# A change to a kernel

A Trainium2 kernel in raw Bass. Each change is traced through the code before it is run; then its result is given, and at the end why.

## The inputs

From the reference program:

~~~python
kernel_name = 'mk_conv_attn_hybrid_d2_conv_nhwc768_r4_7c8586'
~~~

The reference program's inputs, by name, type and shape:

~~~text
x: float32 [16, 16, 16, 192]
L0_conv_W1: float32 [192, 192]
L0_conv_b1: float32 [192]
L1_attn_ln_w: float32 [192]
L1_attn_ln_b: float32 [192]
L1_attn_W_hidden: float32 [768, 192]
L1_attn_b_hidden: float32 [768]
L1_attn_W_qk: float32 [32, 192]
L1_attn_b_qk: float32 [32]
L1_attn_gamma: float32 [2, 32]
L1_attn_beta: float32 [2, 32]
L1_attn_W_out: float32 [192, 384]
L1_attn_b_out: float32 [192]
L1_ffn_Wr: float32 [8, 192]
L1_ffn_Wi: float32 [8, 768, 192]
L1_ffn_bi: float32 [8, 768]
L1_ffn_Wo: float32 [8, 192, 768]
L1_ffn_bo: float32 [8, 192]
~~~

## The kernel

This version passes the check below. Parts that the changes do not touch are left out, as marked.

~~~python
from contextlib import ExitStack
import numpy as np
import concourse.bass as bass
from concourse import mybir
IMAGES, SIDE, D = 16, 16, 192
TOKENS = IMAGES * SIDE * SIDE
SEQ = SIDE * SIDE
P = 128
HALVES = SEQ // P
GROUPS = 32
GC = D // GROUPS
BLOCK = 3
# ... lines 13 to 17 left out
HID = 2 * D
QK = 32
EXPERTS, FF = 8, 768
FCHUNKS = FF // P
KA = P
KB = D - P
BIAS_HI, BIAS_LO = KB, 96
KBB = BIAS_LO + 1
VR = HID + EXPERTS
SLICE = VR + HID
OUT_W = D + EXPERTS
assert 2 * KB == P and BIAS_LO > BIAS_HI
REGION = TOKENS + P
SPARE = EXPERTS * REGION
# ... lines 32 to 46 left out
SCALED = IMAGES - 4
# ... lines 48 to 54 left out
CONST_AT, CONST_W = {}, 0
# ... lines 56 to 61 left out
        lo, _ = CONST_AT[name]
# ... lines 63 to 101 left out
def wait(eng, sem, value):
    if isinstance(value, int) and value <= 0:
        return
    eng.wait_ge(sem, value)
def wait_alone(eng, sem, value, held):
    eng.wait_ge(held, 16)
    eng.wait_ge(sem, value)
class Chain:
    def __init__(self, eng, sem):
        self.eng, self.sem, self.count, self.extra = eng, sem, 0, 0
# ... lines 112 to 114 left out
    def wait(self):
        self.eng.wait_ge(self.sem, self.count + self.extra)
# ... lines 117 to 119 left out
def pipeline(eng, step, first, last, ahead, behind, unroll=1, parity=False, chain=None, per=0, upto=None, skip=0):
# ... lines 121 to 124 left out
    lo, hi = behind + 1 + skip, (n if upto is None else upto) - ahead
# ... lines 126 to 140 left out
def build(nc, x, consts, w1, b1, ln_w, ln_b, w_hid, w_qk, b_hid, b_qk, b_i, gamma, beta, w_out, w_out_t, b_out, b_col, w_r,
# ... lines 142 to 144 left out
    ds = bass.ds
    lists = nc.dram_tensor("lists", (SPARE + TWO, ROW), f32, kind="Internal").ap()
    ctx = ExitStack()
    with ctx:
        def sb(name, shape, dt=f32):
            return ctx.enter_context(nc.sbuf_tensor(name, shape, dt))
        def sem(name):
            return ctx.enter_context(nc.semaphore(name))
        const = sb("const", [P, CONST_W])
        def K(name, rows=P):
            lo, hi = CONST_AT[name]
            return const[0:rows, lo:hi]
        w_o_sb = sb("w_o_sb", [P, EXPERTS, FCHUNKS, D])
        X = sb("X", [P, IMAGES * HALVES, D])
# ... lines 159 to 173 left out
        mixed = conv_only[0:FCH, NKC * D:(NKC + NFC) * D].rearrange("p (k c) -> p k c", c=D)
        stats = sb("stats", [P, HALVES, 6])
        mom = sb("mom", [P, HALVES, 2])
        w_qk_sb = sb("w_qk_sb", [P, 2, QK])
        w_qk_hi = sb("w_qk_hi", [P, 2, QK], f32r)
# ... lines 179 to 189 stand in the diff
        ln_neg = sb("ln_neg", [P, IMAGES * HALVES])
        ln_work = sb("ln_work", [P, IMAGES * HALVES])
        n_scale = sb("n_scale", [P, IMAGES * HALVES])
        n_bias = sb("n_bias", [P, IMAGES * HALVES])
        r_scale = sb("r_scale", [P, IMAGES * HALVES])
        r_bias = sb("r_bias", [P, IMAGES * HALVES])
# ... lines 196 to 199 left out
        nB_bias = sb("nB_bias", [KBB, SEQ], f32r)
        zT, qT, kT = (xc[0:QK, :, :, :].rearrange("p a t c -> p (a t c)")[:, n * SEQ:(n + 1) * SEQ] for n in range(3))
        hT = sb("hT", [P, 2, FCHUNKS, TWO])
        in_hT = hT[:, :, :, :].rearrange("p b f n -> p (b f n)")
        v_sb = in_hT[:, 0:HALVES * HID].rearrange("p (t c) -> p t c", c=HID)
# ... lines 205 to 211 left out
        u_scale = sb("u_scale", [P, HALVES])
        u_bias = sb("u_bias", [P, HALVES])
# ... lines 214 to 220 stand in the diff
        row_b = sb("row_b", [P, HALVES, ROW])
        before_bf = sb("before_bf", [P, P], bf16)
# ... lines 223 to 262 left out
        def late_buffer(width, rows=P):
            at = late_at[0]
            late_at[0] += width
            assert late_at[0] <= LATE * 2 * FF
            return late[0:rows, at:at + width]
        hid_in = late_buffer(2 * SLICE).rearrange("p (k f) -> p k f", k=2)
        b_hi = late_buffer(SLICE, KBB)
# ... lines 270 to 275 stand in the diff
        b_o_sb = sb("b_o_sb", [P, EXPERTS, D])
# ... lines 277 to 285 left out
        ps = ctx.enter_context(nc.psum_tensor("ps", [P, 8, 512], f32))
# ... lines 287 to 291 left out
        ps_z = ps[0:QK, 1, 0:SEQ]
        ps_sim = ps[:, 1, :].rearrange("p (t n) -> p t n", t=HALVES)
        ps_v = ps[:, 2:4, 0:HID]
        ps_vr = ps[:, 2:4, 0:VR]
        ps_av = ps[:, 2:4, :].rearrange("p b (k n) -> p (b k) n", n=SEQ)[:, 0:HID // P, :]
        ps_gate = ps[:, 4:6, :].rearrange("p b (k n) -> p (b k) n", n=SEQ)[:, 0:HID // P, :]
        ps_out = ps[:, 6, 0:HALVES * OUT_W].rearrange("p (t c) -> p t c", c=OUT_W)
# ... lines 299 to 303 left out
        ps_sums = ps[:, 7, prep_at[2]:prep_at[3]].rearrange("p (n e) -> p n e", n=2)
# ... lines 305 to 308 left out
        ld_const, ld_rest, ld_w1, ld_attn, ld_exp = (sem(f"ld_{n}") for n in ("const", "rest", "w1", "attn", "exp"))
        ld_x = [sem(f"ld_x{n}") for n in range(len(X_GROUPS))]
        ld_hid, ld_prep, wide_done, prep_ps, prep_done = (
            sem(n) for n in ("ld_hid", "ld_prep", "wide_done", "prep_ps", "prep_done"))
# ... lines 313 to 317 left out
        ones_set = sem("ones_set")
# ... lines 319 to 324 left out
        mix_ps, mix_done, conv_ps, conv_read = (
            sem(n) for n in ("mix_ps", "mix_done", "conv_ps", "conv_read"))
        scales_done = sem("scales_done")
        normed_done, nT_ps, nT_done, z_ps, z_done, qk_done = (
# ... lines 329 to 337 stand in the diff
            sem(n) for n in ("in_row_done", "prefix_ps", "prefix_read", "diff_done", "tanh_done",
                             "slots_done"))
        ids_a_done, ids_b_done, scattered = sem("ids_a_done"), sem("ids_b_done"), sem("scattered")
        sum_done = sem("sum_done")
# ... lines 342 to 362 left out
        def absent(i, n=IMAGES):
            return isinstance(i, int) and not 0 <= i < n
        def under_conv(i):
            return isinstance(i, int) and i == 0
        def tiles(i):
            return ds(i * HALVES, HALVES)
# ... lines 369 to 372 left out
        def pad_lists(eng, experts, done):
            eng.wait_ge(ends_done, 1)
            for e in experts:
                at = eng.value_load(list_end[0:1, e:e + 1], min_val=e * REGION, max_val=e * REGION + TOKENS)
                eng.dma_start(lists[ds(at, P), :], pad_rows[:, :]).then_inc(done, 16)
        @block.sync
        def _(sp):
            split = CONST_AT["ones"][1]
            sp.dma_start(const[:, 0:split], consts[:, 0:split]).then_inc(ld_const, 16)
            first = 0
            for n, (group, images) in enumerate(zip(ld_x, X_GROUPS)):
                here = slice(first * HALVES, (first + images) * HALVES)
                sp.dma_start(X[:, here, :], x[:, here, :]).then_inc(group, 16)
# ... lines 386 to 388 left out
                if n == 2:
# ... lines 390 to 392 left out
                    sp.dma_start(w_qk_sb[:, :, :], w_qk).then_inc(ld_hid, 16)
# ... lines 394 to 406 stand in the diff
            for e in range(EXPERTS):
# ... lines 408 to 413 left out
            def store(i):
                wait_alone(sp, t2_done, i + 1, ld_const)
                sp.dma_start(ov[:, tiles(i), :], X[:, tiles(i), :]).then_inc(stored, 16)
# ... lines 417 to 421 left out
            def load_tile(j, odd):
                at = sp.value_load(tile_row[0:1, ds(j, 1)], min_val=0, max_val=SPARE)
                n = rows_of(j)
                sp.dma_start(slot_rows[:, odd, 0:n, 0:ROW],
                             lists[ds(at, n * P), :].rearrange("(p t) c -> p t c", t=n)).then_inc(rows_in[odd], 16)
            sp.wait_ge(tiles_done, 2)
            sp.wait_ge(scattered, 16 * 2 * HALVES * (IMAGES - 2))
# ... lines 429 to 431 left out
            def load_next(j, odd):
                wait_alone(sp, sT_ps, j - 1, ld_const)
# ... lines 434 to 440 left out
            sp.wait_ge(scattered, 16 * 2 * HALVES * IMAGES)
# ... lines 442 to 448 left out
        def _(pool):
            chain = Chain(pool, pool_self)
# ... lines 451 to 457 stand in the diff
            chain.link(pool.memset(ln_b_wide, 0.0))
# ... lines 459 to 465 stand in the diff
                    last = pool.tensor_scalar(b_wide[:, k, :], K("ones", KC), b_col_sb[:, k:k + 1], None, ALU.mult)
# ... lines 467 to 477 left out
                chain.link(pool.tensor_copy(before_bf[:, :], K("before")))
                pool.tensor_copy(ones_bf[:, :], K("ones")).then_inc(bf_set, 1)
                pool.wait_ge(bf_set, 1)
            def conv_step(i, odd):
                if isinstance(i, int) and i == IMAGES - 2:
                    set_up_lists()
                if not absent(i + 3):
                    wait(pool, xn_done, i + 2)
                    wait(pool, sq_done, i + 2)
                    wait_alone(pool, gmean_done, i + 4, ld_const)
                    pool.tensor_tensor(grouped(xc[:, 1 - odd, :, :]), grouped(X[:, tiles(i + 3), :]),
                                       over_channels(gmean[:, :]), ALU.subtract).then_inc(xc_done, 1)
                if isinstance(i, int) and i == 0:
                    widen()
                if not absent(i + 2):
                    wait_alone(pool, grs_done, i + 3, ld_const)
                    wait(pool, coef_ps, i + 2)
# ... lines 495 to 497 left out
            def attn_step(i):
                r = i - 1
                if not absent(r):
# ... lines 501 to 511 stand in the diff
                        ids = rows[:, :, ID:ID + 1].bitcast(i32)
                        pool.tensor_tensor(ids, ids, next_ids[:, :].unsqueeze(2), ALU.add).then_inc(ids_done, 1)
                    wait_alone(pool, row_a_done, r + 1, ld_const)
                    pool.tensor_copy(row_b[:, :, DATA:ROW], row_a[:, :, DATA:ROW]).then_inc(row_b_done, 1)
                    wait_alone(pool, ids_a_done, r + 1, ld_const)
                    pool.wait_ge(ids_b_done, r + 1)
                    pool.wait_ge(row_b_done, r + 1)
                    pool.wait_ge(weights_done, r + 1)
                    pool.wait_ge(slots_done, r + 1)
                    for c, rows in enumerate((row_a, row_b)):
                        for t in range(HALVES):
# ... lines 523 to 529 stand in the diff
            def add_rows(j, odd, nth):
                n = rows_of(j)
                pool.wait_ge(y_done[odd], nth)
                wait(pool, added, added_before(j))
                pool.tensor_tensor(y_id[:, odd, 0:n], y_row[:, odd, 0:n], no_offset[:, 0:n],
                                   ALU.add).then_inc(id_done[odd], 1)
                wait_alone(pool, id_done[odd], nth, ld_const)
# ... lines 537 to 548 left out
        def _(act):
            act.dma_start(w1_sb[0:KC, :, :], w1).then_inc(ld_w1, 16)
            act.dma_start(w1_sb[KC:KC + 1, NKC - 1, :], b1).then_inc(ld_w1, 16)
            def normalise(i):
                wait(act, nT_ps, i)
                act.wait_ge(scales_done, 1 if isinstance(i, int) and i <= 2 else 2)
                for t in range(HALVES):
                    at = ds(i * HALVES + t, 1)
                    for dst, src in ((slice(0, D), slice(0, D)), (slice(D, WIDE), slice(KA, D))):
                        last = act.activation(normed[:, t, dst].unsqueeze(1), X[:, at, src], ACT.Identity,
                                              bias=n_bias[:, at], scale=n_scale[:, at])
                last.then_inc(normed_done, 1)
            def weight_high_parts():
# ... lines 562 to 567 left out
                act.activation(w_hi[:, :, HID:VR], hid_in[:, :, HID:VR], ACT.Copy).then_inc(hi_done, 1)
            def bias_high_parts():
                act.wait_ge(parts_done, 1)
                act.wait_ge(prep_ps, 1)
                hi, lo = slice(BIAS_HI, BIAS_HI + 1), slice(BIAS_LO, BIAS_LO + 1)
# ... lines 573 to 578 stand in the diff
                hi, lo = slice(BIAS_HI, BIAS_HI + 1), slice(BIAS_LO, BIAS_LO + 1)
                act.activation(w_lo[hi, 1, VR:SLICE], ps_b_hid[hi, :], ACT.Copy)
                act.activation(b_hi[lo, VR:SLICE].bitcast(f32r), ps_b_hid[lo, :], ACT.Copy).then_inc(bias_hi_done, 1)
            def conv_step(i, odd):
                if not absent(i + 3):
                    act.wait_ge(xc_done, i + 4)
                    wait(act, gsq_in, i + 3)
# ... lines 586 to 595 left out
                if not absent(i + 1):
                    act.wait_ge(coef_ps, i + 2)
                    act.activation(coef[0:KC, :, :], ps_coef, ACT.Copy).then_inc(coef_done, 1)
                if isinstance(i, int) and i == 0:
                    weight_high_parts()
            pipeline(act, conv_step, **CONV)
# ... lines 602 to 616 stand in the diff
                    act.wait_ge(sim_done, i + 1)
                    act.activation(attnT[:, :, :], simT[:, :, :], ACT.Square).then_inc(attn_done, 1)
                if not absent(i):
                    act.wait_ge(gate_ps, i + 1)
                    act.activation(gateT[:, :, :], ps_gate, ACT.Silu).then_inc(gate_done, 1)
                if not absent(i + 1):
# ... lines 623 to 628 stand in the diff
                    act.activation(tanh_d[:, :], diff[:, :], ACT.Tanh, scale=0.5).then_inc(tanh_done, 1)
                    wait_alone(act, u_done, r + 1, ld_const)
                    for t in range(HALVES):
                        at = ds(r * HALVES + t, 1)
# ... lines 633 to 643 stand in the diff
            def moe_step(j, odd):
                if not absent(j + 1, MOE_TILES):
                    if isinstance(j, int) and j + 1 == FIRST_TILES:
                        act.wait_ge(tiles_done, 6)
                    e = act.value_load(tile_expert[0:1, ds(j + 1, 1)], min_val=0, max_val=EXPERTS - 1)
                    wait(act, h_ps, j * (FCHUNKS // 2))
                    for k in range(2):
                        here = slice(k * FF, (k + 1) * FF)
                        act.activation(we_hi[:, 1 - odd, here].unsqueeze(1), we_all[:, ds(e, 1), here],
                                       ACT.Copy).then_inc(we_hi_done, 1)
# ... lines 654 to 663 left out
                if not absent(j + 1, MOE_TILES):
# ... lines 665 to 667 left out
                    act.activation(sB[:, 0:n], ps_sT[:, 1, 0:n], ACT.Copy).then_inc(sT_hi_done, 1)
# ... lines 669 to 672 left out
        def _(dve):
# ... lines 674 to 692 left out
            def weight_low_parts():
# ... lines 694 to 701 left out
                dve.tensor_tensor(w_lo[:, :, HID:VR], hid_in[:, :, HID:VR], w_hi[:, :, HID:VR].bitcast(f32),
                                  ALU.subtract).then_inc(parts_done, 1)
            def bias_low_parts():
                dve.wait_ge(bias_hi_done, 1)
                dve.wait_ge(parts_done, 1)
                hi, lo = slice(BIAS_HI, BIAS_HI + 1), slice(BIAS_LO, BIAS_LO + 1)
                dve.tensor_tensor(w_lo[lo, 1, 0:HID], ps_b_hid[lo, :], b_hi[lo, 0:HID], ALU.subtract)
# ... lines 709 to 714 stand in the diff
            def gate_bias_low():
                dve.wait_ge(bias_hi_done, 2)
                lo = slice(BIAS_LO, BIAS_LO + 1)
                dve.tensor_tensor(w_lo[lo, 1, VR:SLICE], ps_b_hid[lo, :], b_hi[lo, VR:SLICE],
                                  ALU.subtract).then_inc(prep_done, 1)
            def low_parts(i):
                wait_alone(dve, nT_hi_done, i + 1, ld_const)
                dve.tensor_tensor(nA_lo[:, :], ps_nT[:, 0, :], nA_hi.bitcast(f32), ALU.subtract)
                dve.tensor_tensor(nB[KB:P, :], ps_nT[KB:P, 1, :], nB[KB:P, :].bitcast(f32),
                                  ALU.subtract).then_inc(nT_done, 1)
            def conv_step(i, odd):
                if not absent(i + 3):
                    dve.wait_ge(gsum_done, i + 4)
                    wait(dve, xc_done, i + 3)
# ... lines 729 to 731 left out
                if not absent(i - 1):
                    dve.wait_ge(conv_ps, i)
                    dve.tensor_tensor(X[:, tiles(i - 1), :], X[:, tiles(i - 1), :], ps_conv,
                                      ALU.add).then_inc(conv_read, 1)
                if not absent(i + 2):
# ... lines 737 to 739 left out
                    wait(dve, xn_done, i + 2)
# ... lines 741 to 793 left out
            def first_scales(lo, hi):
                mean, var, rs = moments[:, lo:hi, 0], moments[:, lo:hi, 1], rs1[:, lo:hi]
                v, neg, work = ln_var[:, lo:hi], ln_neg[:, lo:hi], ln_work[:, lo:hi]
                dve.tensor_scalar(neg, var, -0.5, -0.5 * LN_EPS, ALU.mult, ALU.add)
                chain.link(dve.tensor_scalar(v, var, LN_EPS, None, ALU.add))
                chain.link(rsqrt(rs, v, neg, work))
                chain.mark(dve.tensor_scalar(r_scale[:, lo:hi], rs, 1.0, None, ALU.add))
                chain.link(dve.tensor_tensor(a_scale[:, lo:hi], v, rs, ALU.mult))
                chain.link(dve.tensor_tensor(a_scale[:, lo:hi], a_scale[:, lo:hi], r_scale[:, lo:hi], ALU.mult))
                dve.scalar_tensor_tensor(r_bias[:, lo:hi], mean, -1.0, rs, ALU.mult, ALU.mult)
            def second_scales(lo, hi):
                mean, var, rs = moments[:, lo:hi, 0], moments[:, lo:hi, 1], rs1[:, lo:hi]
                v, neg, work = ln_var[:, lo:hi], ln_neg[:, lo:hi], ln_work[:, lo:hi]
                ns, nb = n_scale[:, lo:hi], n_bias[:, lo:hi]
                chain.link(dve.tensor_tensor(work, var, rs, ALU.mult))
                chain.link(dve.tensor_tensor(work, work, rs, ALU.mult))
                dve.tensor_scalar(neg, work, -0.5, -0.5 * LN_EPS, ALU.mult, ALU.add)
                chain.link(dve.tensor_scalar(v, work, LN_EPS, None, ALU.add))
                chain.link(dve.tensor_tensor(a_scale[:, lo:hi], a_scale[:, lo:hi], v, ALU.mult))
                chain.link(rsqrt(ns, v, neg, work))
                chain.link(dve.tensor_tensor(a_scale[:, lo:hi], a_scale[:, lo:hi], ns, ALU.mult))
                chain.link(dve.tensor_tensor(ns, ns, rs, ALU.mult))
                dve.scalar_tensor_tensor(nb, mean, -1.0, ns, ALU.mult, ALU.mult).then_inc(scales_done, 1)
            def conv_or_scales(i, odd):
# ... lines 818 to 822 left out
                if isinstance(i, int) and i == SCALED:
                    first_scales(0, SCALED * HALVES)
                if isinstance(i, int) and i == SCALED + 1:
                    second_scales(0, SCALED * HALVES)
# ... lines 827 to 838 stand in the diff
                own = logits[:, :, :].unsqueeze(3).broadcast_to(shape)
                dve.tensor_tensor(above[:, :, :, :], other, own, ALU.is_gt)
                chain.link(dve.tensor_tensor(equal[:, :, :, :], other, own, ALU.is_equal))
                lower = K("lower").rearrange("p (a b) -> p a b", b=EXPERTS).unsqueeze(1).broadcast_to(shape)
                chain.link(dve.tensor_tensor(equal[:, :, :, :], equal[:, :, :, :], lower, ALU.mult))
                chain.link(dve.tensor_tensor(above[:, :, :, :], above[:, :, :, :], equal[:, :, :, :], ALU.add))
                chain.link(dve.tensor_reduce(rank[:, :, :], above[:, :, :, :], AX.X, ALU.add))
# ... lines 846 to 848 left out
                chain.link(last)
# ... lines 850 to 855 stand in the diff
                chain.link(dve.tensor_tensor(picked[:, :, :], chosen[:, :, :], both, ALU.mult))
                chain.link(dve.tensor_reduce(top[:, :, :], picked[:, :, :].rearrange(
                    "p c (t e) -> p c t e", e=EXPERTS), AX.X, ALU.add))
                chain.mark(dve.tensor_tensor(diff[:, :], top[:, 0, :], top[:, 1, :], ALU.subtract))
# ... lines 860 to 864 left out
            def place(r):
                wait_alone(dve, prefix_read, r + 1, ld_const)
                wait(dve, scattered, r * (16 * 2 * HALVES))
# ... lines 868 to 870 left out
                with nc.allow_low_precision(reason="whole numbers below 2**24"):
                    dve.tensor_reduce(slots[:, :, :], picked[:, :, :].rearrange("p c (t e) -> p c t e", e=EXPERTS),
                                      AX.X, ALU.add).then_inc(slots_done, 1)
# ... lines 874 to 877 left out
                last.then_inc(weights_done, 1)
            def make_table(ends, firsts, rows_short, before, per, out_n):
                steps, at = ("tile_rows", "tile_at") if per == P else ("pair_rows", "pair_at")
# ... lines 881 to 897 left out
                dve.tensor_reduce(table[:, out_n, :], table_parts[:, :, :], AX.X, ALU.add).then_inc(table_in, 1)
# ... lines 899 to 903 left out
            def store_table(n, lo, hi, from_lo):
# ... lines 905 to 907 left out
                dve.tensor_scalar(tile_expert[:, lo:hi], ps_table[n][:, P + from_lo:P + from_lo + hi - lo],
                                  float(EXPERTS - 1), None, ALU.min).then_inc(tiles_done, 1)
                dve.wait_ge(tiles_done, 2 * n + 2)
            def first_table():
                make_table(list_earlier[:, :], K("list_base"), TWO - 1, 0, TWO, 0)
# ... lines 913 to 919 stand in the diff
                wait(dve, u_pow_done, r)
# ... lines 921 to 936 stand in the diff
                    last = dve.scalar_tensor_tensor(logits[:, t, :], r_sum, mean_left[:, t:t + 1], both_parts[:, t, :],
                                                    ALU.mult, ALU.add)
                chain.link(last)
            def scale_tokens(r):
                wait_alone(dve, u_pow_done, r + 1, ld_const)
                work = newton[:, 0:HALVES]
                chain.link(dve.tensor_tensor(work, u_neg[:, :], u_pow[:, :], ALU.mult))
                chain.link(dve.tensor_tensor(work, work, u_pow[:, :], ALU.mult))
                wait(dve, row_a_done, r)
                chain.link(dve.scalar_tensor_tensor(u_scale[:, :], work, 1.5, u_pow[:, :], ALU.add, ALU.mult))
                dve.scalar_tensor_tensor(u_bias[:, :], mom[:, :, 0], -1.0, u_scale[:, :],
                                         ALU.mult, ALU.mult).then_inc(u_done, 1)
                wait(dve, tanh_done, r)
                dve.tensor_tensor(diff[:, :], diff[:, :], u_scale[:, :], ALU.mult).then_inc(diff_done, 1)
            def attn_step(i):
                r = i - 1
                if not absent(r):
                    finish_tokens(r)
# ... lines 955 to 969 stand in the diff
                    dve.wait_ge(gate_done, i + 1)
                    for k, (lo, hi) in enumerate(((0, 2), (2, 3))):
                        dve.wait_ge(av_ps, 2 * i + 1 + k)
                        dve.tensor_tensor(gatedT[:, lo:hi, :], ps_av[:, lo:hi, :], gateT[:, lo:hi, :],
                                          ALU.mult).then_inc(gated_done, 1)
# ... lines 975 to 987 stand in the diff
            dve.tensor_copy(list_end[:, :], list_at[:, :]).then_inc(ends_done, 1)
            def moe_step(j, odd):
                if not absent(j + 1, MOE_TILES):
# ... lines 991 to 995 left out
                    for k in range(2):
                        here = slice(k * FF, (k + 1) * FF)
                        wait_alone(dve, we_hi_done, 2 * j + 3 + k, ld_const)
# ... lines 999 to 1001 left out
                if not absent(j + 1, MOE_TILES):
                    n = rows_of(j + 1)
                    wait_alone(dve, sT_hi_done, j + 2, ld_const)
                    dve.tensor_tensor(sA_lo[:, 0:n * P], ps_sT[:, 0, 0:n * P], sA_hi[:, 0:n * P].bitcast(f32),
                                      ALU.subtract)
                    dve.tensor_tensor(sB[KB:P, 0:n * P], ps_sT[KB:P, 1, 0:n * P], sB[KB:P, 0:n * P].bitcast(f32),
                                      ALU.subtract).then_inc(sT_done, 1)
                    dve.tensor_copy(meta[:, ds(j + 1, 1), 0:n, :],
                                    slot_rows[:, 1 - odd, 0:n, ID:WEIGHT + 1].bitcast(i32).unsqueeze(1)).then_inc(meta_done, 1)
# ... lines 1011 to 1014 left out
                if not absent(j - 1, MOE_TILES):
# ... lines 1016 to 1019 left out
                    wait(dve, added, added_before(p - 1))
# ... lines 1021 to 1033 left out
                    store_table(2, PAIRS, MOE_TILES, 0)
            pipeline(dve, moe_step, **MOE, skip=2)
# ... lines 1036 to 1042 stand in the diff
                pe.transpose(dst[:, 0, here], rows[:, 0:KA], K("ident"))
                return pe.transpose(dst[:, 1, here], rows[:, KA:WIDE], K("ident"))
# ... lines 1045 to 1050 left out
            def transpose_normed(i):
                pe.wait_ge(normed_done, i + 1)
# ... lines 1053 to 1056 left out
            def folded_bias(dst, source, bias):
                mm(dst, ln_b_wide[:, 0, :], source[:, 0, :], True, False)
                mm(dst, ln_b_wide[0:KB, 1, :], source[0:KB, 1, :], False, False)
                return mm(dst, K("bias_rows", 1), bias, False, True)
            def prepare_gate():
                pe.wait_ge(prep_done, 1)
                folded_bias(ps_b_hid, hid_in[:, :, VR:SLICE], b_hid_sb[:, VR:SLICE]).then_inc(prep_ps, 1)
# ... lines 1064 to 1070 stand in the diff
                    mm(ps_sums[:, 0, :], K("ones", KC), w_r_sb[:, k, :], k == 0, k == NKC - 1)
                for k in range(NKC):
                    mm(ps_sums[:, 1, :], b_wide[:, k, :], w_r_sb[:, k, :], k == 0, k == NKC - 1)
                for c in range(HID // P):
# ... lines 1075 to 1078 left out
            def conv_step(i, odd):
# ... lines 1080 to 1099 left out
                if not absent(i + 4):
                    pe.wait_ge(gsum_in, i + 5)
                    wait(pe, gmean_done, i + 4)
                    mm(ps_gsum, K("ones"), gsum[:, :]).then_inc(gsum_done, 1)
# ... lines 1104 to 1109 left out
                if not absent(i):
                    pe.wait_ge(mix_done, i + 1)
                    wait(pe, conv_read, i)
                    mm(ps_conv[:, 0, :], K("inv0a", FCH), mixed[:, 0, :], True, False)
                    mm(ps_conv[:, 0, :], K("inv0b", FCH), mixed[:, 1, :], False, True)
                    mm(ps_conv[:, 1, :], K("inv1b", FCH), mixed[:, 1, :], True, False)
                    mm(ps_conv[:, 1, :], K("inv1c", FCH), mixed[:, 2, :], False, True).then_inc(conv_ps, 1)
                if not absent(i + 3):
                    pe.wait_ge(gsq_in, i + 4)
# ... lines 1119 to 1125 stand in the diff
                wA, wB, wA_lo, wB_lo = hi[:, 0, columns], hi[:, 1, columns], lo[:, 0, columns], lo[0:KBB, 1, columns]
                pairs = ((wA, nA_hi[:, at]), (wA, nA_lo[:, at]), (wB, nB[:, at]), (wB_lo, nB_bias[:, at]),
                         (wA_lo, nA_hi[:, at]))
                for n, (w, x_part) in enumerate(pairs):
# ... lines 1130 to 1132 left out
            def z_product(i):
                pe.wait_ge(nT_done, i + 1)
                pe.wait_ge(nB_bias_done, i + 1)
                products(ps_z, w_qk_hi, w_qk_lo, slice(0, QK), False).then_inc(z_ps, 1)
# ... lines 1137 to 1142 left out
            def attn_step(i):
# ... lines 1144 to 1148 left out
                if not absent(i):
                    pe.wait_ge(qk_done, i + 1)
                    for t in range(HALVES):
# ... lines 1152 to 1157 stand in the diff
                if not absent(i + 1) and not under_conv(i + 1):
# ... lines 1159 to 1165 stand in the diff
                    attend(2).then_inc(av_ps, 1)
                if not absent(r):
                    pe.wait_ge(in_row_done, r + 1)
                    wait(pe, prefix_read, r)
                    mm(ps_rows_before, before_bf[:, :], in_row[:, :])
                    mm(ps_rows_all, ones_bf[:, :], in_row[:, :]).then_inc(prefix_ps, 1)
                if not absent(i + 1):
# ... lines 1173 to 1183 stand in the diff
            pipeline(pe, attn_step, **ATTN)
            pe.wait_ge(tiles_done, 2)
            def moe_step(j, odd):
                if not absent(j, MOE_TILES):
# ... lines 1188 to 1191 left out
                    for f in range(FCHUNKS):
                        if f == 3 and not absent(j - 1, MOE_TILES):
                            e = pe.value_load(tile_expert[0:1, ds(j - 1, 1)], min_val=0, max_val=EXPERTS - 1)
                        if f % 2 == 0:
                            wait(pe, h_done, (j - 1) * (FCHUNKS // 2) + f // 2 + 1)
# ... lines 1197 to 1228 left out
def kernel(x, L0_conv_W1, L0_conv_b1, L1_attn_ln_w, L1_attn_ln_b, L1_attn_W_hidden, L1_attn_b_hidden,
# ... lines 1230 to 1253 left out
    arrays = {
        "x": np.ascontiguousarray(np.asarray(x).reshape(ROWS_P, P, D).swapaxes(0, 1)), "consts": shape_constants(),
        "w1": packed(L0_conv_W1, KC), "b1": np.asarray(L0_conv_b1).reshape(1, D),
        "ln_w": columns(L1_attn_ln_w), "ln_b": columns(L1_attn_ln_b),
        "w_hid": w_hid, "w_qk": w_qk, "b_hid": b_hid,
        "b_qk": np.asarray(L1_attn_b_qk).reshape(1, -1), "b_i": np.ascontiguousarray(b_i.T),
# ... lines 1260 to 1266 stand in the diff
    }
    nc = bacc.Bacc("TRN2", target_bir_lowering=False, num_devices=1)
# ... lines 1269 to 1276 left out
~~~

## The check

Each version is built for the chip and then run in the instruction-level simulator with its race detector on. The run must end, and the outputs must be finite and agree with the reference within bounds. A version can fail by a data race, a semaphore race, a deadlock, NaN or inf, wrong values, a read of memory that it has not written, or a refusal by the build. The simulator fills memory that was never written with NaN and refuses most reads of bytes that still belong to an earlier tile.

## Change 1, to the kernel above

~~~diff
--- before.py
+++ after.py
@@ -179,11 +179,12 @@
         w_qk_lo = sb("w_qk_lo", [P, 2, QK], f32r)
         w_out_sb = sb("w_out_sb", [P, HID // P, OUT_W])
         sums = sb("sums", [P, 2, EXPERTS])
-        r_sum, r_bias_out = sums[:, 0, :], sums[:, 1, :]
+        r_sum = sums[:, 0, :]
+        out_bias = sb("out_bias", [KBB, OUT_W], f32r)
+        bias_select = sb("bias_select", [KBB, P], f32r)
         a_scale = sb("a_scale", [P, IMAGES * HALVES])
         ln_sb = sb("ln_sb", [P, 2, 2])
         gb_sb = sb("gb_sb", [QK, 4])
-        b_out_sb = sb("b_out_sb", [P, D])
         w_r_sb = sb("w_r_sb", [KC, NKC, EXPERTS])
         rs1 = sb("rs1", [P, IMAGES * HALVES])
         ln_var = sb("ln_var", [P, IMAGES * HALVES])
@@ -214,7 +215,7 @@
         u_pow = sb("u_pow", [P, HALVES])
         minus_half = sb("minus_half", [P, HALVES])
         next_ids = sb("next_ids", [P, HALVES], i32)
-        from_base = sb("from_base", [P, HALVES, EXPERTS])
+        base_r = sb("base_r", [P, HALVES, EXPERTS])
         both_parts = sb("both_parts", [P, HALVES, EXPERTS])
         mean_left = sb("mean_left", [P, HALVES])
         row_a = sb("row_a", [P, HALVES, ROW])
@@ -270,6 +271,7 @@
         b_hid_sb, b_qk_sb, b_qk_hi = late_buffer(SLICE, 1), late_buffer(QK, 1), late_buffer(QK, KBB)
         w_out_t_sb = late_buffer(NKC * HID, KC).rearrange("p (k f) -> p k f", k=NKC)
         b_col_sb = late_buffer(NKC, KC)
+        out_b, out_b_hi = (sb(n, [KBB, OUT_W]) for n in ("out_b", "out_b_hi"))
         b_wide = late_buffer(NKC * P, KC).rearrange("p (k n) -> p k n", k=NKC)
         ln_b_wide = late_buffer(2 * KBB).rearrange("p (k n) -> p k n", k=2)
         b_i_sb = sb("b_i_sb", [P, EXPERTS * FCHUNKS])
@@ -329,9 +331,9 @@
             sem(n) for n in ("normed_done", "nT_ps", "nT_done", "z_ps", "z_done", "qk_done"))
         v_ps, v_done, sim_ps, sim_done, attn_done, gate_ps, gate_done = (
             sem(n) for n in ("v_ps", "v_done", "sim_ps", "sim_done", "attn_done", "gate_ps", "gate_done"))
-        av_ps, gated_done, out_ps, base_done, t2_done = (
-            sem(n) for n in ("av_ps", "gated_done", "out_ps", "base_done", "t2_done"))
-        weights_done, l1_done, out_read = sem("weights_done"), sem("l1_done"), sem("out_read")
+        av_ps, gated_done, out_ps, t2_done = (
+            sem(n) for n in ("av_ps", "gated_done", "out_ps", "t2_done"))
+        weights_done, out_read = sem("weights_done"), sem("out_read")
         u_var_done, u_pow_done, u_done = sem("u_var_done"), sem("u_pow_done"), sem("u_done")
         row_a_done, row_b_done = sem("row_a_done"), sem("row_b_done")
         in_row_done, prefix_ps, prefix_read, diff_done, tanh_done, slots_done = (
@@ -394,13 +396,14 @@
                     sp.dma_start(w_r_sb[:, :, :], w_r).then_inc(ld_prep, 16)
                     sp.dma_start(w_out_t_sb, w_out_t).then_inc(ld_prep, 16)
                     sp.dma_start(b_col_sb, b_col).then_inc(ld_prep, 16)
+                    for row in (BIAS_HI, BIAS_LO):
+                        sp.dma_start(out_b[row:row + 1, 0:D], b_out).then_inc(ld_prep, 16)
                     sp.dma_start(b_hid_sb, b_hid).then_inc(ld_prep, 16)
                     sp.dma_start(b_qk_sb, b_qk).then_inc(ld_prep, 16)
                     sp.dma_start(w_out_sb[:, :, 0:D], w_out).then_inc(ld_prep, 16)
             sp.dma_start(b_i_sb[:, :], b_i).then_inc(ld_attn, 16)
             sp.dma_start(gb_sb[:, 0:2], gamma).then_inc(ld_attn, 16)
             sp.dma_start(gb_sb[:, 2:4], beta).then_inc(ld_attn, 16)
-            sp.dma_start(b_out_sb[:, :], b_out.partition_broadcast(P)).then_inc(ld_attn, 16)
             sp.dma_start(b_o_sb[:, :, :], b_o.partition_broadcast(P)).then_inc(ld_attn, 16)
             for e in range(EXPERTS - LATE):
                 sp.dma_start(we_all[:, e, :], w_i[:, e, :]).then_inc(ld_wi, 16)
@@ -451,7 +454,11 @@
             last_rows = ((coef[KC:KC + 1, NKC - 1, :], 1.0),
                          (nB_bias[KB:KBB - 1, :].bitcast(f32), 0.0),
                          (nB_bias[BIAS_HI:BIAS_HI + 1, :].bitcast(f32), 1.0),
-                         (nB_bias[BIAS_LO:BIAS_LO + 1, :].bitcast(f32), 1.0))
+                         (nB_bias[BIAS_LO:BIAS_LO + 1, :].bitcast(f32), 1.0),
+                         (out_bias[0:KBB - 1, :].bitcast(f32), 0.0),
+                         (bias_select[0:KBB - 1, :].bitcast(f32), 0.0),
+                         (bias_select[BIAS_HI:BIAS_HI + 1, :].bitcast(f32), 1.0),
+                         (bias_select[BIAS_LO:BIAS_LO + 1, :].bitcast(f32), 1.0))
             for n, (dst, value) in enumerate(last_rows):
                 pool.memset(dst, value).then_inc(ones_set, 1)
                 pool.wait_ge(ones_set, n + 1)
@@ -459,7 +466,7 @@
             pool.wait_ge(ld_const, 16)
             def widen():
                 pool.wait_ge(ld_hid, 16 * 4)
-                pool.wait_ge(ld_prep, 16 * 6)
+                pool.wait_ge(ld_prep, 16 * 8)
                 for row in (BIAS_HI, BIAS_LO):
                     pool.tensor_copy(ln_b_wide[:, :, row:row + 1], ln_sb[:, 1, :].unsqueeze(2))
                 for k in range(NKC):
@@ -501,11 +508,6 @@
                     wait_alone(pool, u_var_done, r + 1, ld_const)
                     wait(pool, u_done, r)
                     pool.tensor_tensor(u_pow[:, :], u_var[:, :], minus_half[:, :], ALU.pow).then_inc(u_pow_done, 1)
-                if not absent(i):
-                    whole = X[:, tiles(i), :]
-                    wait_alone(pool, sum_done, i + 1, ld_const)
-                    pool.tensor_tensor(whole, whole, b_out_sb[:, :].unsqueeze(1).broadcast_to((P, HALVES, D)),
-                                       ALU.add).then_inc(base_done, 1)
                 if not absent(r):
                     wait(pool, scattered, r * (16 * 2 * HALVES))
                     for rows, ids_done in ((row_a, ids_a_done), (row_b, ids_b_done)):
@@ -523,7 +525,7 @@
                             pool.indirect_dma_start(
                                 out=lists, out_offset=bass.IndirectOffsetOnAxis(ap=slots[:, c, t:t + 1], axis=0),
                                 in_=rows[:, t, :], in_offset=None).then_inc(scattered, 16)
-            pool.wait_ge(ld_attn, 16 * 5)
+            pool.wait_ge(ld_attn, 16 * 4)
             pipeline(pool, attn_step, **ATTN)
             pad_lists(pool, range(EXPERTS // 2, EXPERTS), padded_late)
             pool.wait_ge(stored, 16 * (IMAGES + 1))
@@ -573,6 +575,11 @@
                 act.activation(w_lo[hi, 1, 0:HID], ps_b_hid[hi, :], ACT.Copy)
                 act.activation(b_hi[lo, 0:HID].bitcast(f32r), ps_b_hid[lo, :], ACT.Copy)
                 act.activation(w_qk_lo[hi, 1, :], ps_b_qk[hi, :], ACT.Copy)
+                act.wait_ge(ones_set, 8)
+                act.activation(out_bias[hi, 0:D], out_b[hi, 0:D], ACT.Copy)
+                act.activation(out_bias[hi, D:OUT_W], ps_sums[hi, 1, :], ACT.Copy)
+                act.activation(out_b_hi[lo, 0:D].bitcast(f32r), out_b[lo, 0:D], ACT.Copy)
+                act.activation(out_b_hi[lo, D:OUT_W].bitcast(f32r), ps_sums[lo, 1, :], ACT.Copy)
                 act.activation(b_qk_hi[lo, :].bitcast(f32r), ps_b_qk[lo, :], ACT.Copy).then_inc(bias_hi_done, 1)
             def gate_bias_high():
                 act.wait_ge(prep_ps, 2)
@@ -602,15 +609,10 @@
             def attn_step(i):
                 r = i - 1
                 if not absent(i):
-                    wait_alone(act, normed_done, i + 1, ld_const)
-                    for t in range(HALVES):
-                        at = ds(i * HALVES + t, 1)
-                        last = act.activation(X[:, at, :], X[:, at, :], ACT.Identity, bias=r_bias[:, at],
-                                              scale=r_scale[:, at])
-                    last.then_inc(sum_done, 1)
-                if not absent(i):
                     act.wait_ge(v_ps, i + 1)
-                    act.activation(v_sb[:, :, :], ps_v, ACT.Silu).then_inc(v_done, 1)
+                    act.activation(v_sb[:, :, :], ps_v, ACT.Silu)
+                    wait(act, out_read, i)
+                    act.activation(base_r[:, :, :], ps_vr[:, :, HID:VR], ACT.Copy).then_inc(v_done, 1)
                 if not absent(i):
                     act.wait_ge(sim_ps, i + 1)
                     act.activation(simT[:, :, :], ps_sim, ACT.Relu, scale=1.0 / SEQ).then_inc(sim_done, 1)
@@ -623,6 +625,23 @@
                     act.wait_ge(nT_ps, i + 2)
                     act.activation(nB_bias[0:KB, :], ps_nT[0:KB, 1, :], ACT.Copy).then_inc(nB_bias_done, 1)
                     act.activation(n_hi[:, :, :], ps_nT, ACT.Copy).then_inc(nT_hi_done, 1)
+                if not absent(i):
+                    wait_alone(act, normed_done, i + 1, ld_const)
+                    for t in range(HALVES):
+                        at = ds(i * HALVES + t, 1)
+                        last = act.activation(X[:, at, :], X[:, at, :], ACT.Identity, bias=r_bias[:, at],
+                                              scale=r_scale[:, at])
+                    last.then_inc(sum_done, 1)
+                if not absent(i + 2):
+                    normalise(i + 2)
+                if not absent(i + 1):
+                    act.wait_ge(z_ps, i + 2)
+                    act.activation(zT[:, :], ps_z, ACT.Silu).then_inc(z_done, 1)
+                    act.wait_ge(z_done, i + 2)
+                    for n, dst in enumerate((qT, kT)):
+                        last = act.activation(dst[:, :], zT[:, :], ACT.Identity, bias=gb_sb[:, 2 + n:3 + n],
+                                              scale=gb_sb[:, n:n + 1])
+                    last.then_inc(qk_done, 1)
                 if not absent(r):
                     wait(act, scattered, r * (16 * 2 * HALVES))
                     act.wait_ge(diff_done, r + 1)
@@ -633,11 +652,7 @@
                         last = act.activation(row_a[:, t, DATA:ROW].unsqueeze(1), X[:, at, :], ACT.Identity,
                                               bias=u_bias[:, t:t + 1], scale=u_scale[:, t:t + 1])
                     last.then_inc(row_a_done, 1)
-                if not absent(i + 1):
-                    act.wait_ge(z_ps, i + 2)
-                    act.activation(zT[:, :], ps_z, ACT.Silu).then_inc(z_done, 1)
-                if not absent(i + 2):
-                    normalise(i + 2)
+            act.wait_ge(ld_attn, 16 * 4)
             pipeline(act, attn_step, **ATTN)
             act.wait_ge(ld_wi, 16 * EXPERTS)
             act.wait_ge(tiles_done, 2)
@@ -709,6 +724,8 @@
                 dve.tensor_tensor(w_qk_lo[lo, 1, :], ps_b_qk[lo, :], b_qk_hi[lo, :], ALU.subtract)
                 for row in (hi, lo):
                     dve.memset(w_lo[row, 1, HID:VR].bitcast(f32), 0.0)
+                dve.tensor_tensor(out_bias[lo, 0:D], out_b[lo, 0:D], out_b_hi[lo, 0:D], ALU.subtract)
+                dve.tensor_tensor(out_bias[lo, D:OUT_W], ps_sums[lo, 1, :], out_b_hi[lo, D:OUT_W], ALU.subtract)
                 dve.tensor_copy(w_out_sb[:, :, D:OUT_W], ps_out_r)
                 dve.tensor_copy(sums[:, :, :], ps_sums).then_inc(prep_done, 1)
                 dve.wait_ge(prep_done, 1)
@@ -827,12 +844,6 @@
                 if isinstance(i, int) and i == SCALED + 2:
                     gate_bias_low()
             pipeline(dve, conv_or_scales, **CONV, chain=chain, per=12)
-            def query_key(i):
-                dve.wait_ge(z_done, i + 1)
-                for n, dst in enumerate((qT, kT)):
-                    last = dve.tensor_scalar(dst[:, :], zT[:, :], gb_sb[:, n:n + 1], gb_sb[:, 2 + n:3 + n],
-                                             ALU.mult, ALU.add)
-                last.then_inc(qk_done, 1)
             def choose(r):
                 shape = (P, HALVES, EXPERTS, EXPERTS)
                 other = logits[:, :, :].unsqueeze(2).broadcast_to(shape)
@@ -850,6 +861,7 @@
                 by_expert = chosen[:, :, :].rearrange("p c (t e) -> p e c t", e=EXPERTS)
                 with nc.allow_low_precision(reason="whole numbers up to 2"):
                     dve.tensor_reduce(in_row[:, :], by_expert, AX.XY, ALU.add).then_inc(in_row_done, 1)
+            def weigh(r):
                 dve.tensor_tensor(in_first[:, :], chosen[:, 0, 0:EXPERTS], chosen[:, 1, 0:EXPERTS], ALU.add)
                 both = logits[:, :, :].rearrange("p t e -> p (t e)").unsqueeze(1).broadcast_to(
                     (P, 2, HALVES * EXPERTS))
@@ -913,7 +925,7 @@
                 after_pairs(list_first[:, :], K("list_base"), FIRST_TILES)
             def finish_tokens(r):
                 dve.wait_ge(out_ps, r + 1)
-                dve.wait_ge(base_done, r + 1)
+                dve.wait_ge(sum_done, r + 1)
                 dve.tensor_tensor(X[:, tiles(r), :], X[:, tiles(r), :], ps_out[:, :, 0:D], ALU.add).then_inc(t2_done, 1)
                 wait_alone(dve, t2_done, r + 1, ld_const)
                 token_moments(r)
@@ -921,16 +933,11 @@
                 dve.tensor_scalar(u_neg[:, :], mom[:, :, 1], -0.5, -0.5 * LN_EPS, ALU.mult, ALU.add)
                 dve.tensor_scalar(u_var[:, :], mom[:, :, 1], LN_EPS, None, ALU.add).then_inc(u_var_done, 1)
                 dve.tensor_tensor(mean_left[:, :], moments[:, tiles(r), 0], mom[:, :, 0], ALU.subtract)
-                dve.tensor_tensor(both_parts[:, :, :], ps_out[:, :, D:OUT_W], from_base[:, :, :],
-                                  ALU.add).then_inc(out_read, 1)
-            def logits_of_base(i):
-                dve.wait_ge(v_done, i + 1)
-                wait(dve, out_read, i)
                 for t in range(HALVES):
-                    a = a_scale[:, ds(i * HALVES + t, 1)]
-                    last = dve.scalar_tensor_tensor(from_base[:, t, :], ps_vr[:, t, HID:VR], a, r_bias_out,
+                    a = a_scale[:, ds(r * HALVES + t, 1)]
+                    last = dve.scalar_tensor_tensor(both_parts[:, t, :], base_r[:, t, :], a, ps_out[:, t, D:OUT_W],
                                                     ALU.mult, ALU.add)
-                last.then_inc(l1_done, 1)
+                last.then_inc(out_read, 1)
             def logits_of_tokens(r):
                 wait_alone(dve, out_read, r + 1, ld_const)
                 for t in range(HALVES):
@@ -955,15 +962,9 @@
                 if isinstance(i, int) and i == IMAGES:
                     dve.wait_ge(table_ps, 1)
                     store_table(0, 0, FIRST_TILES, 0)
-                if not absent(i):
-                    logits_of_base(i)
                 if not absent(r):
                     logits_of_tokens(r)
                     choose(r)
-                    scale_tokens(r)
-                if isinstance(i, int) and i == 0:
-                    first_scales(SCALED * HALVES, IMAGES * HALVES)
-                    second_scales(SCALED * HALVES, IMAGES * HALVES)
                 if not absent(i + 1) and not under_conv(i + 1):
                     low_parts(i + 1)
                 if not absent(i):
@@ -975,13 +976,16 @@
                 if isinstance(i, int) and i == IMAGES - 1:
                     chain.link(dve.tensor_copy(list_earlier[:, :], list_at[:, :]))
                 if not absent(r):
+                    weigh(r)
+                    scale_tokens(r)
                     count(r)
                     place(r)
-                if not absent(i + 1):
-                    query_key(i + 1)
+                if isinstance(i, int) and i == 0:
+                    first_scales(SCALED * HALVES, IMAGES * HALVES)
+                    second_scales(SCALED * HALVES, IMAGES * HALVES)
                 if isinstance(i, int) and i == IMAGES - 1:
                     first_table()
-            dve.wait_ge(ld_attn, 16 * 5)
+            dve.wait_ge(ld_attn, 16 * 4)
             dve.wait_ge(pads_ready, 1)
             dve.wait_ge(ld_rest, 16)
             pipeline(dve, attn_step, **ATTN, chain=chain, per=15)
@@ -1036,7 +1040,7 @@
         @block.tensor
         def _(pe):
             pe.wait_ge(ld_const, 16)
-            pe.wait_ge(ones_set, 4)
+            pe.wait_ge(ones_set, 8)
             def mm(dst, lhsT, rhs, start=True, stop=True):
                 return pe.matmul(dst, lhsT, rhs, start=start, stop=stop)
             def turn_rows(dst, rows, here):
@@ -1064,7 +1068,7 @@
             def prepare():
                 pe.wait_ge(wide_done, 1)
                 pe.wait_ge(ld_hid, 16 * 4)
-                pe.wait_ge(ld_prep, 16 * 6)
+                pe.wait_ge(ld_prep, 16 * 8)
                 folded_bias(ps_b_hid, hid_in[:, :, 0:HID], b_hid_sb[:, 0:HID])
                 folded_bias(ps_b_qk, w_qk_sb, b_qk_sb)
                 for k in range(NKC):
@@ -1119,7 +1123,7 @@
                     wait(pe, grs_done, i + 3)
                     mm(ps_gsq, K("ones"), gsq[:, :]).then_inc(gsq_done, 1)
             pipeline(pe, conv_step, **CONV)
-            pe.wait_ge(ld_attn, 16 * 5)
+            pe.wait_ge(ld_attn, 16 * 4)
             pe.wait_ge(bf_set, 1)
             pe.wait_ge(prep_done, 2)
             def products(dst, hi, lo, columns, n_first, at=slice(0, SEQ)):
@@ -1152,6 +1156,8 @@
                         last = mm(ps_sim[:, t, :], kT[:, t * P:(t + 1) * P], qT[:, :])
                     last.then_inc(sim_ps, 1)
                 if not absent(i):
+                    if isinstance(i, int) and i == 0:
+                        pe.wait_ge(conv_read, IMAGES)
                     gates(0)
                     gates(1)
                     gates(2).then_inc(gate_ps, 1)
@@ -1159,7 +1165,6 @@
                     transpose_normed(i + 1)
                 if not absent(i):
                     pe.wait_ge(v_done, i + 1)
-                    pe.wait_ge(l1_done, i + 1)
                     pe.wait_ge(attn_done, i + 1)
                     attend(0)
                     attend(1).then_inc(av_ps, 1)
@@ -1173,11 +1178,14 @@
                     z_product(i + 1)
                 if not absent(i):
                     wait(pe, out_read, i)
-                    pe.wait_ge(gated_done, 2 * i + 2)
                     for t in range(HALVES):
-                        for c in range(HID // P):
+                        mm(ps_out[:, t, :], bias_select[:, :], out_bias[:, :], t == 0, False)
+                    for c in range(HID // P):
+                        if c != 1:
+                            pe.wait_ge(gated_done, 2 * i + 1 + c // 2)
+                        for t in range(HALVES):
                             last = mm(ps_out[:, t, :], gatedT[:, c, t * P:(t + 1) * P], w_out_sb[:, c, :],
-                                      c == 0, c == HID // P - 1)
+                                      False, c == HID // P - 1 and t == HALVES - 1)
                     last.then_inc(out_ps, 1)
                 if isinstance(i, int) and i == IMAGES - 1:
                     turn_table((0,))
@@ -1260,7 +1268,7 @@
         "gamma": np.ascontiguousarray(np.asarray(L1_attn_gamma).T),
         "beta": np.ascontiguousarray(np.asarray(L1_attn_beta).T),
         "w_out": packed(L1_attn_W_out, P), "w_out_t": packed(np.asarray(L1_attn_W_out).T, KC),
-        "b_out": np.asarray(L1_attn_b_out),
+        "b_out": np.asarray(L1_attn_b_out).reshape(1, D),
         "b_col": np.ascontiguousarray(np.asarray(L1_attn_b_out).reshape(NKC, KC).T),
         "w_r": packed(L1_ffn_Wr, KC),
         "w_i": w_i, "w_o": packed(L1_ffn_Wo, P), "b_o": np.asarray(L1_ffn_bo),
~~~

### Trace

1. Hunks in order.
- Buffers: `out_bias` and `bias_select` (f32r, 97 rows) are new, `b_out_sb` goes, `from_base` becomes `base_r`, and `out_b`, `out_b_hi` are added.
- Semaphores `base_done` and `l1_done` go.
- SP: two `out_b` row loads on `ld_prep`, one load fewer on `ld_attn`.
- Pool: eight memsets on `ones_set`, `ld_prep` 16*8, the X plus b_out add removed, `ld_attn` 16*4.
- ACT: hi parts of `out_bias`, copy into `base_r`, residual activation moved later, q/k activations added, `normalise` and z moved before `row_a`.
- DVE: low parts of `out_bias`, `query_key` and `logits_of_base` removed, `choose` split into `choose` and `weigh`, second half of the scales moved to the end of step 0.
- PE: `ones_set` 8, `ld_prep` 16*8, `ld_attn` 16*4, a `conv_read` wait at i = 0, a bias matmul, and a reordered bank 6 accumulation.
- Host: `b_out` has shape (1, D).

2. Load counts. `ld_prep` now has w_r, w_out_t, b_col, two `out_b` rows, b_hid, b_qk and w_out: eight, matching 16*8. `ld_attn` has b_i, gamma, beta and b_o: four. Both waits ask for the full sum, so partial completions of several DMAs cannot satisfy them early. `last_rows` has 4 + 4 entries, so `ones_set` ends at 8.

3. Does every row of the 97-row operands get written? KB = 64, BIAS_HI = 64, BIAS_LO = 96. For `out_bias`, rows 0..95 are zeroed, ACT writes row 64 in columns 0:192 and 192:200, and DVE writes row 96 in both column ranges. For `bias_select`, rows 0..95 are 0, then rows 64 and 96 are 1.0, with `pool.wait_ge(ones_set, n + 1)` between the overlapping memsets. ACT writes row 64 only after `act.wait_ge(ones_set, 8)`. No unwritten cell remains.

4. Value of the bias. Row 64 holds the rounded value. Row 96 holds `out_b[lo] - out_b_hi[lo]`, where `out_b_hi[lo]` is the same rounding. Their sum is b_out. Columns D:OUT_W use `ps_sums[...,1,:]`, the old `r_bias_out`, present on all 128 partitions because `b_wide` spans P columns. The `out_b` load is ordered through PE's `ld_prep` wait, then `prep_ps`, then ACT. Both SBUF inputs of the DVE subtraction start at partition 96. PE uses `out_bias` after `prep_done` 2, and the DVE writes precede the first `prep_done` increment.

5. Does the shared start flag in bank 6 lose a partial sum? t = 0 occupies columns 0:200 and t = 1 columns 200:400 of one bank. The only start is on the t = 0 bias matmul. As the Trainium skill's PSUM page states, it clears the written bits of the whole bank, so the t = 1 bias matmul overwrites and all six later ones add. The single stop flag has no effect on the data by that page. Every sum is complete.

6. Gated waits. c = 0 needs `gated_done` 2i+1, which covers chunks 0 and 1. c = 2 needs 2i+2. At i = 0 these are 1 and 2; at i = 15, 31 and 32. The DVE increments once per slice (0,2), (2,3), which agrees. The bias matmul sits after `wait(pe, out_read, i)`, so the DVE has finished reading bank 6. `gatedT` is rewritten after `out_ps` was waited in `finish_tokens`.

7. `base_r`. ACT writes it after `wait(act, out_read, i)`, while DVE reads image i-1 in `finish_tokens(i-1)`, whose last read increments `out_read` to i. The read of image i follows `out_ps`, and PE waited `v_done` i+1 before attending, so the write is visible. `v_done` now rides on the later ACT instruction; ACT is strict FIFO, so `v_sb` is finished too. PE's reuse of banks 2 and 3 waits `v_done`, so `l1_done` is not missed. The formula `base_r * a + ps_out[D:]` equals the old two-step sum.

8. Could that `out_read` wait close a cycle? ACT at step 5 needs `out_read` 5, from DVE step 5's opening, which needs `out_ps` 5 (PE step 4) and `sum_done` 5 (ACT step 4). No edge returns to ACT step 5. At i = 0 the wait is skipped.

9. ACT z placed before `row_a`. `z_ps` i+2 needs PE's z_product after its `in_row_done` r+1 wait. DVE `choose(r)` precedes anything that needs the present `row_a`; of ACT, `scale_tokens` asks only `row_a_done` r and `tanh_done` r, both from the previous step. `nT_done` comes from `low_parts`, after `nT_hi_done`, which ACT issues earlier. No cycle.

10. q and k on ACT. The RAW on `zT` has `act.wait_ge(z_done, i + 2)`. `gb_sb` is loaded before the loop by the new `ld_attn` wait. The overwrite of `qT`, `kT` for i+1 follows `z_ps` i+2, which PE raises after its sim(i) matmuls in program order. `xc` is free, since PE has finished its conv loop, which needs all mixes. Scale columns 0, 1 and bias columns 2, 3 match the old operands.

11. Removed DVE ordering. `qk_done` used to show PE that the DVE had left the conv phase. `pe.wait_ge(conv_read, IMAGES)` restores this before gates at step 0; the last increment is 16. It also showed that `place(r)` had finished before the next sim. Does a later PE write meet the DVE's prefix reads? The declarations of `ps_rows_before` are left out. Banks 0 and 1 are full with nT and sim. In banks 4 and 5 the prefix matmuls would already meet ACT's gate read, and in bank 6 DVE's reads would already meet the output matmuls, in the version that passes. Their own reuse is held by `wait(pe, prefix_read, r)`. The exact bank stays unprinted.

12. Moved scales. `scales_done` 2 is first needed by `normalise(3)` in ACT step 1. DVE reaches it at the end of step 0, needing only gate(0), av(0) and nT(1) work of step 0. `a_scale`, `r_scale` and `r_bias` for images 12 to 15 are read much later. The chain increments of `choose` plus `weigh` equal the former ones, so `per=15` stays valid.

13. Residual on X. ACT writes X(i) after `normed_done` i+1. DVE adds after `sum_done` i+1, the only intermediate writer having been removed. `diff` is still written adjacent to `scale_tokens`. The write of `diff` against the previous tanh rests on the left-out weight lines, as its cross-step order is unchanged.

14. Space. Added 800 + 512 + 1600 bytes, removed 768: net 2144 bytes per partition. The total cannot be formed from the printed lines.

15. Weighing. No fault follows from the printed lines. The riskiest new access is PE's early use of banks 4 to 6 once `qk_done` comes from ACT. The `conv_read` wait closes it at the start and `out_read` closes it for bank 6. What remains is the hidden PSUM layout and the SBUF total. The forecast is a pass.

Verdict before the run: it passes the check (chance of passing: 77 in 100).

### Result

The version passed the check.

## Why change 1 passed

A near version failed with a data race:

~~~text
PsumBankConflict: PSUM bank conflict (core 0): PE WRITE(ps) and the earlier DVE READ(ps) both use PSUM bank 4, partitions 0-31, and nothing orders them: the earlier instruction is DVE instruction #383 and engine PE is only synchronized with DVE instructions through #382.
Prior Instruction I-3211 : DVE TensorTensor wait:S[conv_ps]>=16 out=[dt.float32@X_set+5760:[[6144, 128], [1, 384]]] in=[dt.float32@X_set+5760:[[6144, 128], [1, 384]], dt.float32@ps_set+2048:[[4096, 128], [1, 384]]] op=AluOpType.add  update:S[conv_read]++1
[cut]
~~~

From that version to this one:

~~~diff
--- before.py
+++ after.py
@@ -1157,4 +1157,6 @@
                     last.then_inc(sim_ps, 1)
                 if not absent(i):
+                    if isinstance(i, int) and i == 0:
+                        pe.wait_ge(conv_read, IMAGES)
                     gates(0)
                     gates(1)
@@ -1178,5 +1180,5 @@
                     wait(pe, out_read, i)
                     for t in range(HALVES):
-                        mm(ps_out[:, t, :], bias_select[:, :], out_bias[:, :], True, False)
+                        mm(ps_out[:, t, :], bias_select[:, :], out_bias[:, :], t == 0, False)
                     for c in range(HID // P):
                         if c != 1:
@@ -1184,5 +1186,5 @@
                         for t in range(HALVES):
                             last = mm(ps_out[:, t, :], gatedT[:, c, t * P:(t + 1) * P], w_out_sb[:, c, :],
-                                      False, c == HID // P - 1)
+                                      False, c == HID // P - 1 and t == HALVES - 1)
                     last.then_inc(out_ps, 1)
                 if isinstance(i, int) and i == IMAGES - 1:
~~~

At the start of attention, PE writes the gates into PSUM that the convolution used. The message places the last convolution read in bank 4: DVE instruction #383 waits `S[conv_ps]>=16`, reads 384 floats from `ps_set+2048` (2048 / 512 = bank 4) and raises `conv_read`.

Previously PE's `qk_done` wait also covered that read, because `query_key` ran on DVE after its convolution pipeline. This change moves q and k to ACT, so `qk_done` no longer covers DVE's last convolution read. The near version lacked a replacement, and PE was synchronized with DVE only through #382. The PE write is not named, but is likely `gates(0)`. Here `pe.wait_ge(conv_read, IMAGES)` waits for 16, the value that read completes.

The near version also gave both bias matmuls `True`. By the skill's PSUM page, start clears written bits over the whole 2 KiB bank. The two halves fill columns 0:200 and 200:400 of bank 6, so the t = 1 start would make c = 0 overwrite t = 0's bias. That fault is not run separately, since the race was reported first. `t == 0` leaves one start per bank. The synchronization rule comes from the message, the bit rule from the page.

The trace in hindsight. The forecast was right. Step 11 decided it: it saw that moving q and k to ACT takes away PE's knowledge of DVE's convolution reads, and closed this with the `conv_read` wait at 16. Step 5 correctly closed the shared-bank start flag. Step 11's account of the prefix banks, step 13's account of `diff` and step 14's missing space total rested on left-out lines. The pass settles the doubt about space and, for the simulator, those about prefix reads and `diff`; for these two it does not settle the chip.

To carry over. When an operation moves to another engine but keeps its semaphore, list what the old engine's program order made that semaphore prove, and check that each later PSUM reuse is still ordered after the old engine's last read. When two accumulations are open at once in the same bank and quadrant, check that the later one carries no start flag that clears the earlier one's bits.
